# A change to a kernel

A Trainium2 kernel in raw Bass. Each change is traced through the code before it is run; then its result is given, and at the end why.

## The inputs

The reference program's inputs, by name, type and shape:

~~~text
x: float32 [16, 256, 128, 128]
L0_conv_w1: float32 [256, 256]
L0_conv_b1: float32 [256]
L0_conv_w2: float32 [256, 256]
L0_conv_b2: float32 [256]
L1_conv_attn_w1: float32 [64, 256]
L1_conv_attn_w2: float32 [256, 64]
L1_conv_refine_w: float32 [256, 1, 3, 3]
L1_conv_refine_b: float32 [256]
~~~

## The kernel

This version passes the check below. Parts that the changes do not touch are left out, as marked.

~~~python
from contextlib import ExitStack
import concourse.bass as bass
from concourse import mybir
ALU = mybir.AluOpType
ACT = mybir.ActivationFunctionType
F32 = mybir.dt.float32
AX_X = mybir.AxisListType.X
P = 128
# ... lines 9 to 16 stand in the diff
    HID = a1t.shape[1]
    GROUP = C // 32
    ROWS = 8
    CP = ROWS * W
    K = H // ROWS
    BANK = 512
# ... lines 23 to 30 stand in the diff
    x1v = x1_dram.rearrange("b (o p) n -> p (b o) n", p=P)
    with ExitStack() as ctx:
        def sb(name, shape):
            return ctx.enter_context(nc.sbuf_tensor(name, shape, F32))
        def sem(name):
            return ctx.enter_context(nc.semaphore(name))
        body = sb("body", [P, HALVES, H + 2, PITCH])
# ... lines 38 to 43 stand in the diff
        w1_s = sb("w1_s", [P, HALVES, C])
        w2_s = sb("w2_s", [P, HALVES, C])
        att1 = sb("att1", [P, HALVES, HID])
        att2 = sb("att2", [HID, C])
        taps = sb("taps", [P, HALVES, 9])
        vecs = sb("vecs", [P, 3, HALVES])
# ... lines 50 to 60 stand in the diff
        u_total = sb("u_total", [P, 4])
        h_stats = sb("h_stats", [P, HALVES, 2 * K, 6])
        h_mv = sb("h_mv", [P, HALVES, 2])
# ... lines 64 to 68 left out
        neg_pivot = sb("neg_pivot", [P, 4])
# ... lines 70 to 76 left out
        grstd = sb("grstd", [P, 4])
# ... lines 78 to 82 left out
        attn = sb("attn", [P, HALVES])
        alpha = sb("alpha", [P, HALVES])
        padk = sb("padk", [P, HALVES])
        u_neg_pivot = sb("u_neg_pivot", [P, HALVES])
# ... lines 87 to 94 left out
        ps_conv = ctx.enter_context(nc.psum_tensor("ps_conv", [P, HALVES, CP], F32))
        ps_dw = ctx.enter_context(nc.psum_tensor("ps_dw", [P, HALVES, CP], F32))
# ... lines 97 to 99 left out
        ps_at = ps_conv[:, 1, BANK:BANK + 2]
        ps_b2 = ps_dw[:, 1, 0:2]
        const_loaded = sem("const_loaded")
        const_pool = sem("const_pool")
        const_dve = sem("const_dve")
        x_loaded = [sem(f"x_loaded{q}") for q in range(2)]
        stat_loaded = [sem(f"stat_loaded{q}") for q in range(2)]
        fin_loaded = [sem(f"fin_loaded{n}") for n in range(4)]
        out_stored = [sem(f"out_stored{n}") for n in range(4)]
        spilled = [sem(f"spilled{q}") for q in range(2)]
        conv1_done = sem("conv1_done")
        h_written = sem("h_written")
        conv2_done = sem("conv2_done")
# ... lines 113 to 118 stand in the diff
        x_pivot = sem("x_pivot")
        x_summed = sem("x_summed")
        relu_done = sem("relu_done")
        leaky_done = sem("leaky_done")
        out_ready = sem("out_ready")
        h_counted = sem("h_counted")
        h_chain = sem("h_chain")
# ... lines 126 to 131 stand in the diff
        H_STEPS = ["top", "aggr0", "aggr1", "ve", "rstd", "w0", "w1", "prod", "neg", "beta"]
# ... lines 133 to 148 stand in the diff
            return ap.rearrange("p (r w) -> p r w", w=W)
        block = ctx.enter_context(nc.Block())
        @block.sync
        def _(sp):
            for dst, src in ((w1_raw[:], w1t.rearrange("(o p) n -> p o n", p=P)),
# ... lines 154 to 158 left out
                sp.dma_start(dst, src).then_inc(const_loaded, 16)
# ... lines 160 to 167 left out
            def reload_fin(b, k, j, q):
                for o in range(HALVES):
                    sp.wait_ge(out_stored[2 * q + o], 16 * (b * (K // 2) + j))
                load_fin(b, k, q)
            def conv1_streams(b, final):
                with sp.Fori(1, K // 2) as j:
                    for q in range(2):
                        k = 2 * j + q
                        sp.wait_ge(conv1_done, b * 2 * K + 2 * (k - 1))
# ... lines 177 to 179 left out
                for q in range(2):
                    sp.wait_ge(conv1_done, b * 2 * K + 2 * (K - 1 + q))
                    load_x(b, q, q)
            def spill_x1(b, k, q):
                sp.wait_ge(x1_half, b * 2 * K + 2 * (k + 1))
                for o in range(HALVES):
                    sp.dma_start(x1v[:, bass.ds(b * HALVES + o, 1), bass.ds(k * CP, CP)]
                                 .rearrange("p a (r w) -> p (a r) w", w=W),
                                 rows(o, k * ROWS + 1, ROWS)).then_inc(spilled[q], 16)
            def conv2_streams(b, last):
# ... lines 190 to 193 left out
                        load_x(b, k + 2, q)
                for q in range(2):
                    spill_x1(b, K - 2 + q, q)
# ... lines 197 to 206 stand in the diff
            conv1_streams(0, False)
            conv2_streams(0, False)
            with sp.Fori(1, B - 1) as b:
                conv1_streams(b, True)
                conv2_streams(b, False)
            conv1_streams(B - 1, True)
# ... lines 213 to 217 left out
        def _(pool):
# ... lines 219 to 235 left out
            def group_rsqrts(n, with_x):
                pool.wait_ge(g_chain, after(G_STEPS, n, "ve"))
                power(grstd[:], tmp4[:], 4).then_inc(g_chain, 1)
                if with_x:
                    pool.wait_ge(x_chain, after(X_STEPS, n, "te"))
                    power(xr[:], xs_[:], 2).then_inc(x_chain, 1)
            def u_rsqrt(b):
                pool.wait_ge(u_chain, after(U_STEPS, b, "te"))
                power(uv[:, 4, :], uv[:, 3, :], 2).then_inc(u_chain, 1)
# ... lines 245 to 258 stand in the diff
                pe.wait_ge(x_loaded[q], 16 * (b * K + j + 1))
                for o in range(HALVES):
                    if not (isinstance(b, int) and isinstance(j, int) and b == 0 and j == 0 and q == 0):
                        pe.wait_ge(h_written, b * 2 * K + 4 * j + 2 * q + o - 1)
                    for n in range(2):
                        for i in range(HALVES):
                            mm = pe.matmul(ps_conv[:, o, n * BANK:(n + 1) * BANK],
# ... lines 266 to 268 left out
                    mm.then_inc(conv1_done, 1)
            def conv1_phase(b):
                pe.wait_ge(x_chain, after(X_STEPS, b, "bias"))
                if not isinstance(b, int):
                    pe.wait_ge(a_chain, after(A_STEPS, b - 1, "sigmoid"))
# ... lines 274 to 278 left out
            def conv2_weights(b):
                pe.wait_ge(h_chain, after(H_STEPS, b, "w1"))
                for o in range(HALVES):
                    for i in range(HALVES):
# ... lines 283 to 296 stand in the diff
                mm.then_inc(conv2_done, 1)
            def dw_half(b, k, o, edge=None):
# ... lines 299 to 310 stand in the diff
                    dw_half(b, k, o, edge)
            def group_product(n, dst, src, before):
                pe.wait_ge(g_chain, after(G_STEPS, n, before))
                pe.matmul(dst, group[:], src, start=True, stop=True).then_inc(g_chain, 1)
            def x_bias(n):
                pe.wait_ge(x_chain, after(X_STEPS, n, "w1"))
                for o in range(HALVES):
                    for i in range(HALVES):
                        mm = pe.matmul(ps_b1[:, o:o + 1], w1_s[:, i, o * P:(o + 1) * P],
                                       mean[:, i:i + 1], start=i == 0, stop=i == HALVES - 1)
                mm.then_inc(x_chain, 1)
            def attention_hidden(b):
                pe.wait_ge(a_chain, after(A_STEPS, b, "pool"))
                for i in range(HALVES):
                    mm = pe.matmul(ps_hid, att1[:, i, :], pooled[:, i:i + 1],
                                   start=i == 0, stop=i == HALVES - 1)
                mm.then_inc(a_chain, 1)
            def attention_out(b):
                pe.wait_ge(a_chain, after(A_STEPS, b, "leaky"))
                for o in range(HALVES):
                    mm = pe.matmul(ps_at[:, o:o + 1], att2[:, o * P:(o + 1) * P], hidden[:],
                                   start=True, stop=True)
# ... lines 333 to 358 stand in the diff
            group_product(0, ps_gm, mean[:], "mean")
            group_product(0, ps_gq, tmp4[:], "q")
            x_bias(0)
            conv1_phase(0)
            with pe.Fori(0, B - 1) as b:
                conv2_phase(b, False)
# ... lines 365 to 367 left out
        def _(act):
            def load_stat(b, k, q, wait=None):
                if wait is not None:
                    act.wait_ge(x_summed, wait)
                act.dma_start(stat_ring[:, q], xv[:, bass.ds(b * HALVES, HALVES), bass.ds(k * CP, CP)]
                              ).then_inc(stat_loaded[q], 16)
            def store_out(b, k, q, o):
# ... lines 375 to 482 stand in the diff
                                     ).then_inc(relu_done, 1)
            def write_h(b, k, o):
                act.wait_ge(conv1_done, b * 2 * K + 2 * k + o + 1)
                nc.scalar.activation(rows(o, k * ROWS + 1, ROWS), grid(ps_conv[:, o]), ACT.Relu,
                                     bias=bias1[:, o:o + 1]).then_inc(h_written, 1)
            def final_phase(b, conv1):
# ... lines 489 to 502 left out
                act.wait_ge(u_chain, after(U_STEPS, b, "rshift"))
# ... lines 504 to 511 left out
                for o in range(HALVES):
                    store_out(b, K - 1, 1, o)
# ... lines 514 to 526 stand in the diff
            with act.Fori(0, B - 1) as b:
                conv2_phase(b, False)
                final_phase(b, True)
            conv2_phase(B - 1, True)
            final_phase(B - 1, False)
            for n in range(4):
                act.wait_ge(out_stored[n], 16 * B * (K // 2))
        @block.vector
        def _(dve):
            V = nc.vector
            def step(chain, steps, n, name, make):
                at = steps.index(name)
                if not (at == 0):
                    dve.wait_ge(chain, n * len(steps) + at)
                make().then_inc(chain, 1)
# ... lines 542 to 561 left out
            def x_steps_to_weights(n):
                s = lambda name, make: step(x_chain, X_STEPS, n, name, make)
                dve.wait_ge(g_chain, after(G_STEPS, n, "rstd"))
# ... lines 565 to 567 left out
                dve.wait_ge(x_chain, after(X_STEPS, n, "rstd"))
                V.tensor_tensor(xs_[:], xr[:], grstd[:, 0:2], ALU.mult).then_inc(x_chain, 1)
# ... lines 570 to 574 left out
                s("bias", lambda: V.tensor_tensor(bias1[:], b1c, ps_b1, ALU.subtract))
# ... lines 576 to 579 left out
            def h_steps(b):
# ... lines 581 to 583 left out
                for i in range(HALVES):
                    V.bn_aggr(h_mv[:, i, :], h_stats[:, i].rearrange("p a b -> p (a b)")
                              ).then_inc(h_chain, 1)
                s("ve", lambda: V.tensor_scalar(h_ve[:], h_mv[:, :, 1], EPS, None, ALU.add))
                for i in range(HALVES):
                    s(f"w{i}", lambda i=i: V.tensor_scalar(w2_s[:, i, :], w2_raw[:, i, :],
                                                           h_rstd[:, i:i + 1], None, ALU.mult))
                s("neg", lambda: V.tensor_tensor(neg_beta2[:], ps_b2, b2c, ALU.subtract))
                s("beta", lambda: V.tensor_scalar(beta2[:], neg_beta2[:], -1.0, None, ALU.mult))
                dve.wait_ge(h_chain, after(H_STEPS, b, "beta"))
                V.tensor_copy(add_back[:, 2:4], beta2[:])
            def write_x1(b, j, q):
# ... lines 596 to 629 stand in the diff
                s("kcols", lambda: V.tensor_tensor(k_cols[:], edge_cols[:], wide, ALU.mult))
                corners = taps[:].rearrange("p o (y x) -> p o y x", x=3)[:, :, 0:3:2, 0:3:2]
# ... lines 632 to 645 stand in the diff
                n = H - ROWS
                lr = body[:, :, 0:n, 1:W + 1:W - 1]
                s("cols", lambda: V.tensor_tensor(lr, lr, k_cols[:].unsqueeze(2).to_broadcast([P, HALVES, n, 2]), ALU.add))
                c = body[:, :, 0, 1:W + 1:W - 1]
                s("corner", lambda: V.tensor_tensor(c, c, k_corner[:, :, 0, :], ALU.subtract))
            def last_edge_steps(b, o):
                s = lambda name, make: step(u_chain, U_STEPS, b, name, make)
                r = body[:, o, H - 1, 1:W + 1]
                dve.wait_ge(u_written, b * 2 * K + 2 * (K - 1) + o + 1)
                s(f"bottom{o}", lambda: V.tensor_scalar(r, r, k_rows[:, o, 1:2], None, ALU.add))
                lr = body[:, o, H - ROWS:H, 1:W + 1:W - 1]
                s(f"cols{o}", lambda: V.tensor_tensor(lr, lr, k_cols[:, o:o + 1, :].to_broadcast([P, ROWS, 2]), ALU.add))
                c = body[:, o, H - 1, 1:W + 1:W - 1]
                s(f"corner{o}", lambda: V.tensor_tensor(c, c, k_corner[:, o, 1, :], ALU.subtract))
            def u_steps(b):
# ... lines 661 to 666 stand in the diff
                s("var", lambda: V.scalar_tensor_tensor(out=v(1), in0=u_total[:, 2:4], scalar=1.0 / NPIX,
                                                        in1=v(1), op0=ALU.mult, op1=ALU.subtract))
                s("vt", lambda: V.scalar_tensor_tensor(out=v(3), in0=v(1), scalar=0.0, in1=alpha[:],
                                                       op0=ALU.max, op1=ALU.mult))
                s("vt2", lambda: V.tensor_tensor(v(3), v(3), alpha[:], ALU.mult))
# ... lines 672 to 676 left out
                dve.wait_ge(m_chain, after(M_STEPS, b, "d"))
# ... lines 678 to 685 left out
                s("last", lambda: V.tensor_tensor(out_shift[:], v(2), beta2[:], ALU.add))
            def conv2_phase(b, last):
                write_x1(b, 0, 0)
                write_x1(b, 0, 1)
                write_x1(b, 1, 0)
                write_u(b, 0, 0, 0, 0)
                write_u(b, 0, 0, 0, 1)
                write_x1(b, 1, 1)
                write_u(b, 1, 0, 1, 0)
                write_u(b, 1, 0, 1, 1)
                with dve.Fori(2, K // 2) as j:
                    for q in range(2):
                        write_x1(b, j, q)
# ... lines 699 to 724 stand in the diff
            def make_out(b, j, q):
                at = b * 2 * K + 4 * j + 2 * q
                for o in range(HALVES):
                    dve.wait_ge(relu_done, at + o + 1)
                    V.scalar_tensor_tensor(out=grid(ps_dw[:, o]), in0=rows(o, (2 * j + q) * ROWS, ROWS),
                                           scalar=slope_scale[:, o:o + 1], in1=grid(ps_dw[:, o]),
                                           op0=ALU.mult, op1=ALU.add).then_inc(leaky_done, 1)
                for o in range(HALVES):
                    dve.wait_ge(fin_loaded[2 * q + o], 16 * (b * (K // 2) + j + 1))
                    dve.wait_ge(leaky_done, at + o + 1)
                    V.scalar_tensor_tensor(out=fin_ring[:, q, o], in0=ps_dw[:, o],
                                           scalar=out_shift[:, o:o + 1], in1=fin_ring[:, q, o],
                                           op0=ALU.add, op1=ALU.add).then_inc(out_ready, 1)
            def count_h(b, j, q):
                for o in range(HALVES):
                    dve.wait_ge(h_written, b * 2 * K + 4 * j + 2 * q + o + 1)
                    for n in range(2):
                        k2 = 4 * j + 2 * q + n
                        ins = V.bn_stats(h_stats[:, o, bass.ds(k2, 1), :].rearrange("p a b -> p (a b)"),
                                         rows(o, 2 * (2 * j + q) * BROWS + 1 + n * BROWS, BROWS))
                    ins.then_inc(h_counted, 1)
            V.memset(part[:], 0.0).then_inc(const_dve, 1)
            V.memset(neg_pivot[:, 2:4], 0.0).then_inc(const_dve, 1)
            V.memset(add_back[:], 0.0).then_inc(const_dve, 1)
            V.memset(body[:], 0.0).then_inc(const_dve, 1)
# ... lines 750 to 756 stand in the diff
                         AX_X).then_inc(const_dve, 1)
# ... lines 758 to 765 stand in the diff
            x_steps_to_weights(0)
            x_steps_to_bias(0)
            u_pivot_step(0)
            with dve.Fori(0, K // 2) as j:
# ... lines 770 to 811 left out
~~~

## The check

Each version is built for the chip and then run in the instruction-level simulator with its race detector on. The run must end, and the outputs must be finite and agree with the reference within bounds. A version can fail by a data race, a semaphore race, a deadlock, NaN or inf, wrong values, a read of memory that it has not written, or a refusal by the build. The simulator fills memory that was never written with NaN and refuses most reads of bytes that still belong to an earlier tile.

## Change 1, to the kernel above

~~~diff
--- before.py
+++ after.py
@@ -9,8 +9,13 @@
 EPS = 1e-5
 SLOPE = 0.01
 TAPS = [(dy, dx) for dy in (-1, 0, 1) for dx in (-1, 0, 1)]
-PE_TAPS = [[4, 1, 7], [4, 1, 7]]
-DVE_TAPS = [[t for t in range(9) if t not in PE_TAPS[o]] for o in range(2)]
+SUMMED_TAPS = [[0, 2, 6], [0, 2, 6]]
+PE_TAPS = [[4, 1], [4, 1, 7]]
+PE_TAIL = [[4, 1, 7, 3], [4, 1, 7, 3]]
+def rest(pe_taps):
+    return [[t for t in range(9) if t not in pe_taps[o] + SUMMED_TAPS[o]] for o in range(2)]
+DVE_TAPS, DVE_TAIL = rest(PE_TAPS), rest(PE_TAIL)
+TAIL = 2
 def conv_preact_kernel(nc, x, w1t, b1, w2t, b2, a1t, a2t, rw, rb, out):
     B, C, H, W = x.shape
     HALVES = C // P
@@ -23,8 +28,8 @@
     BROWS = BANK // W
     NPIX = H * W
     PITCH = W + 2
-    NT = [len(DVE_TAPS[o]) for o in range(HALVES)]
-    assert HALVES == 2 and CP == 2 * BANK and K % 2 == 0
+    NSUM = len(SUMMED_TAPS[0])
+    assert H == W and HALVES == 2 and CP == 2 * BANK and K % 2 == 0
     xv = x.rearrange("b (o p) h w -> p (b o) (h w)", p=P)
     ov = out.rearrange("b (o p) h w -> p (b o) (h w)", p=P)
     x1_dram = nc.dram_tensor("x1_dram", [B, C, NPIX], F32, kind="Internal").ap()
@@ -38,6 +43,8 @@
         x_ring = sb("x_ring", [P, 2, HALVES, CP])
         stat_ring = sb("stat_ring", [P, 2, HALVES, CP])
         fin_ring = sb("fin_ring", [P, 2, HALVES, CP])
+        tap_part = [fin_ring[:, o, 0] for o in range(HALVES)]
+        tap_product = [fin_ring[:, o, 1] for o in range(HALVES)]
         unused = ctx.enter_context(nc.sbuf_tensor("unused", [P, 4, CP], mybir.dt.bfloat16))
         w1_raw = sb("w1_raw", [P, HALVES, C])
         w2_raw = sb("w2_raw", [P, HALVES, C])
@@ -50,11 +57,13 @@
         b1c, b2c, rbc = (vecs[:, i, :] for i in range(3))
         ident = sb("ident", [P, P])
         group = sb("group", [P, P])
-        diag = sb("diag", [P, HALVES, max(map(len, PE_TAPS)), P])
+        diag = sb("diag", [P, HALVES, len(PE_TAIL[0]), P])
         minus_half = sb("minus_half", [P, 4])
         tap_sum = sb("tap_sum", [P, HALVES])
         edge_rows = sb("edge_rows", [P, HALVES, 2])
         edge_cols = sb("edge_cols", [P, HALVES, 2])
+        edge_weight = sb("edge_weight", [P, HALVES])
+        corner_sum = sb("corner_sum", [P, HALVES])
         part = sb("part", [P, 8, K])
         total = sb("total", [P, 8])
         u_part = sb("u_part", [P, 4, K + 2])
@@ -113,6 +122,8 @@
         x1_half = sem("x1_half")
         x1_squared = sem("x1_squared")
         dw_products = sem("dw_products")
+        tap_multiplied = sem("tap_multiplied")
+        tap_summed = sem("tap_summed")
         tap_added = sem("tap_added")
         u_written = sem("u_written")
         u_summed = sem("u_summed")
@@ -126,6 +137,7 @@
         g_chain = sem("g_chain")
         x_chain = sem("x_chain")
         a_chain = sem("a_chain")
+        k_chain = sem("k_chain")
         u_chain = sem("u_chain")
         edge_summed = sem("edge_summed")
         m_chain = sem("m_chain")
@@ -133,16 +145,27 @@
         G_STEPS = ["total", "dm", "dm2", "var", "var0", "mean", "prod", "gmean", "dev", "dev2",
                    "q", "prod2", "ve", "rstd"]
         X_STEPS = ["t", "t2", "te", "rstd", "s", "w0", "w1", "prod", "bias", "pivots", "upivot"]
-        A_STEPS = ["pool", "hid", "copy", "leaky", "att", "sigmoid", "alpha", "k", "krows", "kcols",
-                   "kcorner", "kw", "akw", "c0"]
+        K_STEPS = ["k", "krows", "kcols", "kcorner", "ksum", "kpivot", "kw"]
+        A_STEPS = ["pool", "hid", "copy", "leaky", "att", "sigmoid", "alpha", "akw", "c0"]
         U_STEPS = ["top", "cols", "corner", "bottom0", "cols0", "corner0", "bottom1", "cols1",
                    "corner1", "total", "m", "m2", "var", "vt", "vt2", "te", "rstd", "rscale", "rshift",
                    "sscale", "oshift", "last"]
         M_STEPS = ["mean", "am", "mu", "d"]
         CONST_CLEARED = 4
-        CONST_DVE = CONST_CLEARED + sum(map(len, PE_TAPS)) + 3
+        CONST_DVE = CONST_CLEARED + sum(map(len, PE_TAIL)) + 6
         def after(steps, n, name):
             return n * len(steps) + steps.index(name) + 1
+        def taps_before(b, k, o):
+            each = [len(DVE_TAPS[i]) for i in range(HALVES)]
+            tail = [len(DVE_TAIL[i]) for i in range(HALVES)]
+            whole = (K - TAIL) * sum(each)
+            if isinstance(k, int) and k >= K - TAIL:
+                return b * (whole + TAIL * sum(tail)) + whole + (k - K + TAIL) * sum(tail) + o * tail[0]
+            return b * (whole + TAIL * sum(tail)) + k * sum(each) + o * each[0]
+        def products_before(b, k, o):
+            return (b * K + k) * 2 * NSUM + o * NSUM
+        def sums_before(b, k, o):
+            return (b * K + k) * 2 * (NSUM - 1) + o * (NSUM - 1)
         def rows(o, first, count, c0=1, cn=W):
             return body[:, o, bass.ds(first, count), c0:c0 + cn]
         def grid(ap):
@@ -197,10 +220,8 @@
                     if not last:
                         load_x(b + 1, q, q)
                 for q in range(2):
+                    sp.wait_ge(tap_added, taps_before(b, K - 1, q) + 1)
                     sp.wait_ge(spilled[q], 32 * (b + 1) * (K // 2))
-                    for o in range(HALVES):
-                        if not (isinstance(b, int) and b == 0):
-                            sp.wait_ge(out_stored[2 * q + o], 16 * b * (K // 2))
                     load_fin(b, q, q)
             for q in range(2):
                 load_x(0, q, q)
@@ -245,14 +266,27 @@
             def h_rsqrt(b):
                 pool.wait_ge(h_chain, after(H_STEPS, b, "ve"))
                 power(h_rstd[:], h_ve[:], 2).then_inc(h_chain, 1)
+            def sum_taps(b, k, o):
+                for m in range(1, NSUM):
+                    pool.wait_ge(tap_multiplied, products_before(b, k, o) + m + 1)
+                    if m > 1:
+                        pool.wait_ge(tap_summed, sums_before(b, k, o) + m - 1)
+                    nc.gpsimd.tensor_tensor(tap_part[o], tap_part[o], tap_product[o], ALU.add
+                                            ).then_inc(tap_summed, 1)
+            def conv2_phase(b, with_x):
+                with pool.Fori(0, K - 1) as k:
+                    for o in range(HALVES):
+                        sum_taps(b, k, o)
+                sum_taps(b, K - 1, 0)
+                group_rsqrts(b + 1, with_x)
+                sum_taps(b, K - 1, 1)
+                u_rsqrt(b)
             group_rsqrts(0, True)
             h_rsqrt(0)
             with pool.Fori(0, B - 1) as b:
-                group_rsqrts(b + 1, True)
-                u_rsqrt(b)
+                conv2_phase(b, True)
                 h_rsqrt(b + 1)
-            group_rsqrts(B, False)
-            u_rsqrt(B - 1)
+            conv2_phase(B - 1, False)
         @block.tensor
         def _(pe):
             def conv1_chunk(b, j, q):
@@ -283,14 +317,18 @@
                         mm = pe.matmul(ps_b2[:, o:o + 1], w2_s[:, i, o * P:(o + 1) * P],
                                        h_mv[:, i, 0:1], start=i == 0, stop=i == HALVES - 1)
                 mm.then_inc(h_chain, 1)
-            def conv2_chunk(b, j, q, first=False):
-                k = 2 * j + q
-                if not first:
-                    pe.wait_ge(x1_half, b * 2 * K + 2 * k)
-                for o in range(HALVES):
+            def conv2_chunk(b, k):
+                ps = ps_dw if isinstance(k, int) and k == 1 else ps_conv
+                for o in range(HALVES):
+                    if isinstance(k, int) and k == 1:
+                        pe.wait_ge(h_chain, after(H_STEPS, b, "neg"))
+                    elif isinstance(k, int) and k == 2:
+                        pe.wait_ge(x1_half, b * 2 * K + o + 1)
+                    elif not (isinstance(k, int) and k == 0):
+                        pe.wait_ge(x1_half, b * 2 * K + 2 * k + o - 1)
                     for n in range(2):
                         for i in range(HALVES):
-                            mm = pe.matmul(ps_conv[:, o, n * BANK:(n + 1) * BANK],
+                            mm = pe.matmul(ps[:, o, n * BANK:(n + 1) * BANK],
                                            w2_s[:, i, o * P:(o + 1) * P],
                                            rows(i, k * ROWS + 1 + n * BROWS, BROWS),
                                            start=i == 0, stop=i == HALVES - 1)
@@ -299,12 +337,13 @@
                 pe.wait_ge(x1_half, b * 2 * K + 2 * (k + (1 if edge == "last" else 2)))
                 if edge != "first":
                     pe.wait_ge(u_written, b * 2 * K + 2 * k + o - 1)
+                mine = PE_TAIL[o] if isinstance(k, int) and k >= K - TAIL else PE_TAPS[o]
                 for n in range(2):
-                    for m, t in enumerate(PE_TAPS[o]):
+                    for m, t in enumerate(mine):
                         dy, dx = TAPS[t]
                         mm = pe.matmul(ps_dw[:, o, n * BANK:(n + 1) * BANK], diag[:, o, m],
                                        rows(o, k * ROWS + 1 + dy + n * BROWS, BROWS, 1 + dx),
-                                       start=m == 0, stop=m == len(PE_TAPS[o]) - 1)
+                                       start=m == 0, stop=m == len(mine) - 1)
                 mm.then_inc(dw_products, 1)
             def dw_chunk(b, k, edge=None):
                 for o in range(HALVES):
@@ -333,26 +372,24 @@
                 mm.then_inc(a_chain, 1)
             def conv2_phase(b, last):
                 conv2_weights(b)
-                conv2_chunk(b, 0, 0, first=True)
-                conv2_chunk(b, 0, 1)
-                conv2_chunk(b, 1, 0)
+                for k in range(3):
+                    conv2_chunk(b, k)
                 dw_chunk(b, 0, "first")
-                conv2_chunk(b, 1, 1)
+                conv2_chunk(b, 3)
                 dw_chunk(b, 1)
-                with pe.Fori(2, K // 2) as j:
-                    for q in range(2):
-                        conv2_chunk(b, j, q)
-                        dw_chunk(b, 2 * j + q - 2)
+                with pe.Fori(4, K) as k:
+                    conv2_chunk(b, k)
+                    dw_chunk(b, k - 2)
                 dw_half(b, K - 2, 0)
                 group_product(b + 1, ps_gm, mean[:], "mean")
+                dw_half(b, K - 2, 1)
                 group_product(b + 1, ps_gq, tmp4[:], "q")
-                dw_half(b, K - 2, 1)
+                dw_half(b, K - 1, 0, "last")
                 if not last:
                     x_bias(b + 1)
                 attention_hidden(b)
-                dw_half(b, K - 1, 0, "last")
+                dw_half(b, K - 1, 1, "last")
                 attention_out(b)
-                dw_half(b, K - 1, 1, "last")
             pe.wait_ge(const_pool, 6)
             pe.wait_ge(const_loaded, 16 * 8)
             pe.wait_ge(const_dve, CONST_DVE)
@@ -375,108 +412,130 @@
                 act.wait_ge(out_ready, b * 2 * K + 2 * k + o + 1)
                 act.dma_start(ov[:, bass.ds(b * HALVES + o, 1), bass.ds(k * CP, CP)],
                               fin_ring[:, q, o:o + 1]).then_inc(out_stored[2 * q + o], 16)
-            def x_sums(b, j, q, freed=None):
-                act.wait_ge(stat_loaded[q], 16 * (b * (K // 2) + j + 1))
-                k = 2 * j + q
-                if freed is None:
-                    nc.scalar.mul(neg_pivot[:, 0:2], stat_ring[:, 0, :, 0], -1.0).then_inc(x_pivot, 1)
-                    act.wait_ge(x_pivot, b + 1)
-                for o in range(HALVES):
-                    src = stat_ring[:, q, o, :]
-                    if freed is not None:
-                        freed(o)
-                    nc.scalar.activation(unused[:, 2 + o], src, ACT.Identity,
-                                         accum_out=part[:, o, bass.ds(k, 1)])
-                    nc.scalar.activation(src, src, ACT.Square,
-                                         bias=neg_pivot[:, o:o + 1],
-                                         accum_out=part[:, 4 + o, bass.ds(k, 1)]).then_inc(x_summed, 1)
             def after_x(b, k, o):
-                act.wait_ge(x_summed, b * 2 * K + 2 * k + o + 1)
+                act.wait_ge(x_summed, b * 4 * K + 4 * k + HALVES + o + 1)
             def after_u(b, k, o):
                 act.wait_ge(u_summed, b * 2 * K + 2 * k + o + 1)
             def after_x1(b, k, o):
                 act.wait_ge(x1_squared, b * 2 * K + 2 * k + o + 1)
-            def x1_squares(b, k, freed):
-                for o in range(HALVES):
-                    act.wait_ge(x1_half, b * 2 * K + 2 * k + o + 1)
+            def x_pivots(b):
+                act.wait_ge(stat_loaded[0], 16 * (b * (K // 2) + 1))
+                nc.scalar.mul(neg_pivot[:, 0:2], stat_ring[:, 0, :, 0], -1.0).then_inc(x_pivot, 1)
+                act.wait_ge(x_pivot, b + 1)
+            def x_sums(b, j, q):
+                act.wait_ge(stat_loaded[q], 16 * (b * (K // 2) + j + 1))
+                for o in range(HALVES):
+                    src = stat_ring[:, q, o, :]
+                    nc.scalar.activation(src, src, ACT.Identity,
+                                         accum_out=part[:, o, bass.ds(2 * j + q, 1)]
+                                         ).then_inc(x_summed, 1)
+            def x_squares(b, j, q, freed=None):
+                k = 2 * j + q
+                for o in range(HALVES):
+                    act.wait_ge(x_summed, b * 4 * K + 4 * k + o + 1)
                     if freed is not None:
                         freed(o)
+                    nc.scalar.activation(unused[:, 2 + o], stat_ring[:, q, o, :], ACT.Square,
+                                         bias=neg_pivot[:, o:o + 1],
+                                         accum_out=part[:, 4 + o, bass.ds(k, 1)]).then_inc(x_summed, 1)
+            def x1_squares(b, k):
+                for o in range(HALVES):
+                    act.wait_ge(x1_half, b * 2 * K + 2 * k + o + 1)
+                    if not (isinstance(k, int) and k == 0):
+                        after_x1(b, k - 1, o)
                     nc.scalar.activation(grid(unused[:, o]), rows(o, k * ROWS + 1, ROWS), ACT.Square,
                                          bias=neg_pivot[:, 2 + o:3 + o],
                                          accum_out=part[:, 6 + o, bass.ds(k, 1)]).then_inc(x1_squared, 1)
-            def u_sums(b, k, freed, skip_top=0):
+            def u_squares(b, k, freed, skip_top=0):
                 n = ROWS - skip_top
                 for o in range(HALVES):
                     act.wait_ge(u_written, b * 2 * K + 2 * k + o + 1)
                     freed(o)
-                    src = rows(o, k * ROWS + skip_top, n, 2, W - 2)
-                    for m, func in enumerate((ACT.Identity, ACT.Square)):
-                        dst = unused[:, 2 * (1 - o) + m]
-                        made = nc.scalar.activation(grid(dst)[:, 0:n, 0:W - 2], src, func,
-                                                    bias=u_neg_pivot[:, o:o + 1],
-                                                    accum_out=u_part[:, 2 * m + o, bass.ds(k, 1)])
-                    made.then_inc(u_summed, 1)
+                    nc.scalar.activation(grid(unused[:, 2 + o])[:, 0:n, 0:W - 2],
+                                         rows(o, k * ROWS + skip_top, n, 2, W - 2), ACT.Square,
+                                         bias=u_neg_pivot[:, o:o + 1],
+                                         accum_out=u_part[:, 2 + o, bass.ds(k, 1)]
+                                         ).then_inc(u_summed, 1)
+            def multiply_taps(b, k, o, numbers):
+                for m in numbers:
+                    dy, dx = TAPS[SUMMED_TAPS[o][m]]
+                    if m == 0:
+                        if not (isinstance(k, int) and k == K - 1):
+                            act.wait_ge(x1_half, b * 2 * K + 2 * (k + 1) + o + 1)
+                        if not (isinstance(k, int) and k == 0):
+                            act.wait_ge(tap_added, taps_before(b, k - 1, o) + 1)
+                        else:
+                            for n in range(2):
+                                act.wait_ge(out_stored[2 * o + n], 16 * b * (K // 2))
+                    if m > 1:
+                        act.wait_ge(tap_summed, sums_before(b, k, o) + m - 1)
+                    nc.scalar.activation(grid(tap_part[o] if m == 0 else tap_product[o]),
+                                         rows(o, k * ROWS + 1 + dy, ROWS, 1 + dx), ACT.Copy,
+                                         scale=taps[:, o, SUMMED_TAPS[o][m]:SUMMED_TAPS[o][m] + 1]
+                                         ).then_inc(tap_multiplied, 1)
             def conv2_phase(b, last):
-                def u_freed(k):
-                    def freed(o):
-                        if o == 1:
-                            after_x1(b, k + 3, 1)
-                        elif not last:
-                            after_x(b + 1, k + 2, 1)
-                        elif not isinstance(k, int):
-                            after_u(b, k - 1, 0)
-                    return freed
-                def x_sums_next(j, q, freed):
+                def step(k, j, q, u_k, freed_u, skip_top=0, multiply=True):
+                    x1_squares(b, k)
+                    if multiply:
+                        multiply_taps(b, k - 1, 0, [0, 1])
+                    if u_k is not None:
+                        u_squares(b, u_k, freed_u, skip_top)
+                    if multiply:
+                        multiply_taps(b, k - 1, 0, range(2, NSUM))
                     if not last:
-                        x_sums(b + 1, j, q, freed)
+                        x_sums(b + 1, j, q)
+                    if multiply:
+                        multiply_taps(b, k - 1, 1, [0, 1])
+                    if not last:
+                        x_squares(b + 1, j, q, (lambda o: after_u(b, u_k, o)) if u_k is not None else
+                                  (lambda o: after_x(b + 1, k - 1, o)) if k else None)
+                    if multiply:
+                        multiply_taps(b, k - 1, 1, range(2, NSUM))
                 if not last:
                     for q in range(2):
-                        load_stat(b + 1, q, q, (b + 1) * 2 * K)
-                x1_squares(b, 0, None)
-                x_sums_next(0, 0, None)
-                x_sums_next(0, 1, lambda o: after_x(b + 1, 0, o))
-                x1_squares(b, 1, lambda o: after_x1(b, 0, o))
+                        load_stat(b + 1, q, q, (b + 1) * 4 * K)
+                    x_pivots(b + 1)
+                step(0, 0, 0, None, None, multiply=False)
                 if not last:
-                    for q in range(2):
-                        load_stat(b + 1, 2 + q, q, (b + 1) * 2 * K + 2 * (q + 1))
-                x1_squares(b, 2, lambda o: after_x1(b, 1, o))
-                x_sums_next(1, 0, lambda o: after_x(b + 1, 1, o))
-                x1_squares(b, 3, lambda o: after_x1(b, 2, o))
-                u_sums(b, 0, u_freed(0), skip_top=1)
-                x_sums_next(1, 1, lambda o: after_u(b, 0, 0))
+                    load_stat(b + 1, 2, 0, (b + 1) * 4 * K + 4)
+                step(1, 0, 1, None, None)
+                if not last:
+                    load_stat(b + 1, 3, 1, (b + 1) * 4 * K + 8)
+                step(2, 1, 0, None, None)
+                step(3, 1, 1, 0, lambda o: None if last else after_x(b + 1, 2, o), skip_top=1)
                 with act.Fori(2, K // 2) as j:
                     for q in range(2):
                         k = 2 * j + q
                         if not last:
-                            load_stat(b + 1, k, q, (b + 1) * 2 * K + 2 * (k - 1))
-                        x1_squares(b, k, lambda o: after_u(b, k - 4, 1))
-                        u_sums(b, k - 3, u_freed(k - 3))
-                        x_sums_next(j, q, lambda o: after_u(b, k - 3, 0))
-                u_sums(b, K - 3, lambda o: after_x(b + 1, K - 1, 1) if o == 0 and not last
-                       else after_u(b, K - 4, o))
-                u_sums(b, K - 2, lambda o: after_u(b, K - 3, o))
-                act.wait_ge(a_chain, after(A_STEPS, b, "att"))
-                nc.scalar.activation(attn[:], ps_at, ACT.Sigmoid).then_inc(a_chain, 1)
+                            load_stat(b + 1, k, q, (b + 1) * 4 * K + 4 * (k - 1))
+                        step(k, j, q, k - 3, lambda o: after_u(b, k - 4, o) if last
+                             else after_x(b + 1, k - 1, o))
+                multiply_taps(b, K - 1, 0, [0, 1])
+                u_squares(b, K - 3, lambda o: after_u(b, K - 4, o) if last
+                          else after_x(b + 1, K - 1, o))
+                multiply_taps(b, K - 1, 0, range(2, NSUM))
+                multiply_taps(b, K - 1, 1, [0, 1])
+                u_squares(b, K - 2, lambda o: after_u(b, K - 3, o))
+                multiply_taps(b, K - 1, 1, range(2, NSUM))
                 act.wait_ge(u_chain, after(U_STEPS, b, "corner"))
                 after_u(b, K - 2, 1)
                 for o in range(HALVES):
                     top = rows(o, 0, 1)
                     left_right = body[:, o, 1:H - ROWS, 1:W + 1:W - 1]
                     for n, (src, r, w) in enumerate(((top, 1, W), (left_right, H - ROWS - 1, 2))):
-                        for m, func in enumerate((ACT.Identity, ACT.Square)):
-                            dst = unused[:, 2 * n + m, o * 2 * W:o * 2 * W + r * w]
-                            made = nc.scalar.activation(dst.rearrange("p (r w) -> p r w", w=w), src, func,
-                                                        bias=u_neg_pivot[:, o:o + 1],
-                                                        accum_out=u_part[:, 2 * m + o, K + n:K + n + 1])
+                        dst = unused[:, 2 + n, o * 2 * W:o * 2 * W + r * w]
+                        made = nc.scalar.activation(dst.rearrange("p (r w) -> p r w", w=w), src,
+                                                    ACT.Square, bias=u_neg_pivot[:, o:o + 1],
+                                                    accum_out=u_part[:, 2 + o, K + n:K + n + 1])
                 made.then_inc(edge_summed, 1)
+                act.wait_ge(a_chain, after(A_STEPS, b, "att"))
+                nc.scalar.activation(attn[:], ps_at, ACT.Sigmoid).then_inc(a_chain, 1)
                 act.wait_ge(edge_summed, b + 1)
                 for o in range(HALVES):
                     act.wait_ge(u_chain, after(U_STEPS, b, f"corner{o}"))
-                    for m, func in enumerate((ACT.Identity, ACT.Square)):
-                        made = nc.scalar.activation(grid(unused[:, 2 * o + m]), rows(o, H - ROWS, ROWS),
-                                                    func, bias=u_neg_pivot[:, o:o + 1],
-                                                    accum_out=u_part[:, 2 * m + o, K - 1:K])
-                    made.then_inc(u_summed, 1)
+                    nc.scalar.activation(grid(unused[:, 2 + o]), rows(o, H - ROWS, ROWS),
+                                         ACT.Square, bias=u_neg_pivot[:, o:o + 1],
+                                         accum_out=u_part[:, 2 + o, K - 1:K]).then_inc(u_summed, 1)
             def relu_u(b, k, o):
                 nc.scalar.activation(grid(ps_dw[:, o]), rows(o, k * ROWS, ROWS), ACT.Relu,
                                      bias=relu_shift[:, o:o + 1], scale=relu_scale[:, o:o + 1]
@@ -514,13 +573,17 @@
             act.wait_ge(const_dve, CONST_CLEARED)
             for q in range(2):
                 load_stat(0, q, q)
+            x_pivots(0)
             x_sums(0, 0, 0)
-            x_sums(0, 0, 1, lambda o: after_x(0, 0, o))
+            x_squares(0, 0, 0)
+            x_sums(0, 0, 1)
+            x_squares(0, 0, 1, lambda o: after_x(0, 0, o))
             with act.Fori(1, K // 2) as j:
                 for q in range(2):
-                    load_stat(0, 2 * j + q, q, 2 * (2 * j + q - 1))
+                    load_stat(0, 2 * j + q, q, 4 * (2 * j + q - 1))
                 for q in range(2):
-                    x_sums(0, j, q, lambda o: after_x(0, 2 * j + q - 1, o))
+                    x_sums(0, j, q)
+                    x_squares(0, j, q, lambda o: after_x(0, 2 * j + q - 1, o))
             with act.Fori(0, K) as k:
                 for o in range(HALVES):
                     write_h(0, k, o)
@@ -596,34 +659,41 @@
                 k = 2 * j + q
                 dve.wait_ge(conv2_done, b * K + k + 1)
                 dve.wait_ge(x_loaded[q], 16 * (b * K + K // 2 + j + 1))
-                for o in range(HALVES):
-                    V.scalar_tensor_tensor(out=rows(o, k * ROWS + 1, ROWS), in0=grid(ps_conv[:, o]),
+                ps = ps_dw if isinstance(k, int) and k == 1 else ps_conv
+                for o in range(HALVES):
+                    V.scalar_tensor_tensor(out=rows(o, k * ROWS + 1, ROWS), in0=grid(ps[:, o]),
                                            scalar=neg_beta2[:, o:o + 1], in1=grid(x_ring[:, q, o]),
                                            op0=ALU.max, op1=ALU.add,
                                            accum_out=part[:, 2 + o, bass.ds(k, 1)]).then_inc(x1_half, 1)
             def write_u(b, k, j, q, o):
                 dve.wait_ge(dw_products, b * 2 * K + 2 * k + o + 1)
-                dve.wait_ge(x1_squared, b * 2 * K + 2 * k + o + 1)
-                dve.wait_ge(spilled[q], 32 * (b * (K // 2) + j + 1))
-                before = o * (NT[0] - 1)
-                for m, t in enumerate(DVE_TAPS[o]):
+                dve.wait_ge(tap_summed, sums_before(b, k, o) + NSUM - 1)
+                V.tensor_tensor(ps_dw[:, o], ps_dw[:, o], tap_part[o], ALU.add).then_inc(tap_added, 1)
+                mine = DVE_TAIL[o] if isinstance(k, int) and k >= K - TAIL else DVE_TAPS[o]
+                for m, t in enumerate(mine):
                     dy, dx = TAPS[t]
-                    final = m == NT[o] - 1
-                    if m > 0:
-                        dve.wait_ge(tap_added, (b * K + k) * (NT[0] + NT[1] - 2) + before + m)
-                    ins = V.scalar_tensor_tensor(
-                        out=rows(o, k * ROWS, ROWS) if final else grid(ps_dw[:, o]),
-                        in0=rows(o, k * ROWS + 1 + dy, ROWS, 1 + dx), scalar=taps[:, o, t:t + 1],
-                        in1=grid(ps_dw[:, o]), op0=ALU.mult, op1=ALU.add)
-                    ins.then_inc(u_written if final else tap_added, 1)
+                    src = rows(o, k * ROWS + 1 + dy, ROWS, 1 + dx)
+                    if m == len(mine) - 1:
+                        dve.wait_ge(x1_squared, b * 2 * K + 2 * k + o + 1)
+                        dve.wait_ge(spilled[q], 32 * (b * (K // 2) + j + 1))
+                    dve.wait_ge(tap_added, taps_before(b, k, o) + m + 1)
+                    if m == len(mine) - 1:
+                        V.scalar_tensor_tensor(out=rows(o, k * ROWS, ROWS), in0=src,
+                                               scalar=taps[:, o, t:t + 1], in1=grid(ps_dw[:, o]),
+                                               op0=ALU.mult, op1=ALU.add,
+                                               accum_out=u_part[:, o, bass.ds(k, 1)]
+                                               ).then_inc(u_written, 1)
+                    else:
+                        V.scalar_tensor_tensor(out=grid(ps_dw[:, o]), in0=src,
+                                               scalar=taps[:, o, t:t + 1], in1=grid(ps_dw[:, o]),
+                                               op0=ALU.mult, op1=ALU.add).then_inc(tap_added, 1)
             def hidden_steps(b):
                 s = lambda name, make: step(a_chain, A_STEPS, b, name, make)
                 s("copy", lambda: V.tensor_copy(hidden_raw[:], ps_hid))
                 s("leaky", lambda: V.scalar_tensor_tensor(out=hidden[:], in0=hidden_raw[:], scalar=SLOPE,
                                                           in1=hidden_raw[:], op0=ALU.mult, op1=ALU.max))
-            def a_steps_to_end(b):
-                s = lambda name, make: step(a_chain, A_STEPS, b, name, make)
-                s("alpha", lambda: V.tensor_tensor(alpha[:], attn[:], grstd[:, 2:4], ALU.mult))
+            def k_steps(b):
+                s = lambda name, make: step(k_chain, K_STEPS, b, name, make)
                 s("k", lambda: V.tensor_tensor(padk[:], gmean[:, 2:4], beta2[:], ALU.subtract))
                 wide = padk[:].unsqueeze(2).to_broadcast([P, HALVES, 2])
                 s("krows", lambda: V.tensor_tensor(k_rows[:], edge_rows[:], wide, ALU.mult))
@@ -632,14 +702,20 @@
                 s("kcorner", lambda: V.tensor_tensor(
                     k_corner[:], corners,
                     padk[:].unsqueeze(2).unsqueeze(3).to_broadcast([P, HALVES, 2, 2]), ALU.mult))
+                s("ksum", lambda: V.tensor_tensor(u_part[:, 0:2, K], padk[:], edge_weight[:], ALU.mult))
+                s("kpivot", lambda: V.tensor_scalar(u_part[:, 0:2, K + 1], u_neg_pivot[:],
+                                                    float(NPIX), None, ALU.mult))
                 s("kw", lambda: V.tensor_tensor(v(5), padk[:], tap_sum[:], ALU.mult))
+            def a_steps_to_end(b):
+                s = lambda name, make: step(a_chain, A_STEPS, b, name, make)
+                s("alpha", lambda: V.tensor_tensor(alpha[:], attn[:], grstd[:, 2:4], ALU.mult))
                 s("akw", lambda: V.tensor_tensor(v(5), v(5), alpha[:], ALU.mult))
                 s("c0", lambda: V.tensor_tensor(v(5), rbc, v(5), ALU.subtract))
             def v(i):
                 return uv[:, i, :]
             def edge_steps(b):
                 s = lambda name, make: step(u_chain, U_STEPS, b, name, make)
-                dve.wait_ge(a_chain, after(A_STEPS, b, "c0"))
+                dve.wait_ge(k_chain, after(K_STEPS, b, "kw"))
                 dve.wait_ge(u_summed, b * 2 * K + 2 * (K - 1))
                 t = body[:, :, 0, 1:W + 1]
                 s("top", lambda: V.tensor_tensor(t, t, k_rows[:, :, 0:1].to_broadcast([P, HALVES, W]), ALU.add))
@@ -661,6 +737,7 @@
                 s = lambda name, make: step(u_chain, U_STEPS, b, name, make)
                 side = lambda name, make: step(m_chain, M_STEPS, b, name, make)
                 dve.wait_ge(u_summed, (b + 1) * 2 * K)
+                dve.wait_ge(a_chain, after(A_STEPS, b, "c0"))
                 s("total", lambda: V.reduce_sum(u_total[:], u_part[:], AX_X))
                 s("m", lambda: V.tensor_scalar(v(0), u_total[:, 0:2], 1.0 / NPIX, None, ALU.mult))
                 s("m2", lambda: V.tensor_tensor(v(1), v(0), v(0), ALU.mult))
@@ -699,26 +776,27 @@
                         for o in range(HALVES):
                             write_u(b, 2 * j + q - 2, j - 1, q, o)
                 dve.wait_ge(x1_squared, (b + 1) * 2 * K)
-                dve.wait_ge(x_summed, (b + 2) * 2 * K if not last else B * 2 * K)
+                dve.wait_ge(x_summed, (b + 2) * 4 * K if not last else B * 4 * K)
                 g_steps_to_mean(b + 1)
+                write_u(b, K - 2, K // 2 - 1, 0, 0)
                 g_steps_to_q(b + 1)
+                k_steps(b)
+                write_u(b, K - 2, K // 2 - 1, 0, 1)
                 g_steps_to_ve(b + 1)
-                write_u(b, K - 2, K // 2 - 1, 0, 0)
                 dve.wait_ge(g_chain, after(G_STEPS, b + 1, "rstd"))
                 step(a_chain, A_STEPS, b, "pool",
                      lambda: V.tensor_tensor(pooled[:], dev[:, 2:4], grstd[:, 2:4], ALU.mult))
                 if not last:
                     x_steps_to_weights(b + 1)
-                write_u(b, K - 2, K // 2 - 1, 0, 1)
+                write_u(b, K - 1, K // 2 - 1, 1, 0)
                 hidden_steps(b)
                 if not last:
                     x_steps_to_bias(b + 1)
-                write_u(b, K - 1, K // 2 - 1, 1, 0)
-                a_steps_to_end(b)
                 edge_steps(b)
                 last_edge_steps(b, 0)
                 write_u(b, K - 1, K // 2 - 1, 1, 1)
                 last_edge_steps(b, 1)
+                a_steps_to_end(b)
                 u_steps(b)
                 if not last:
                     u_pivot_step(b + 1)
@@ -750,7 +828,7 @@
             dve.wait_ge(const_loaded, 16 * 8)
             dve.wait_ge(const_pool, 6)
             for o in range(HALVES):
-                for m, t in enumerate(PE_TAPS[o]):
+                for m, t in enumerate(PE_TAIL[o]):
                     V.tensor_scalar(diag[:, o, m, :], ident[:], taps[:, o, t:t + 1], None, ALU.mult
                                     ).then_inc(const_dve, 1)
             V.reduce_sum(edge_rows[:], taps[:].rearrange("p o (y x) -> p o y x", x=3)[:, :, 0:3:2, :],
@@ -758,8 +836,20 @@
             V.reduce_sum(edge_cols[:], taps[:].rearrange("p o (y x) -> p o x y", x=3)[:, :, 0:3:2, :],
                          AX_X).then_inc(const_dve, 1)
             V.reduce_sum(tap_sum[:], taps[:], AX_X).then_inc(const_dve, 1)
-            dve.wait_ge(const_dve, CONST_DVE)
-            dve.wait_ge(x_summed, 2 * K)
+            for o in range(HALVES):
+                V.reduce_sum(corner_sum[:, o:o + 1],
+                             taps[:, o].rearrange("p (y x) -> p y x", x=3)[:, 0:3:2, 0:3:2],
+                             mybir.AxisListType.XY).then_inc(const_dve, 1)
+            dve.wait_ge(const_dve, CONST_DVE - 1)
+            V.tensor_tensor(edge_weight[:], edge_rows[:, :, 0], edge_rows[:, :, 1], ALU.add).then_inc(const_dve, 1)
+            for i in range(2):
+                dve.wait_ge(const_dve, CONST_DVE + i)
+                V.tensor_tensor(edge_weight[:], edge_weight[:], edge_cols[:, :, i], ALU.add).then_inc(const_dve, 1)
+            dve.wait_ge(const_dve, CONST_DVE + 2)
+            V.scalar_tensor_tensor(out=edge_weight[:], in0=edge_weight[:], scalar=float(W), in1=corner_sum[:],
+                                   op0=ALU.mult, op1=ALU.subtract).then_inc(const_dve, 1)
+            dve.wait_ge(const_dve, CONST_DVE + 3)
+            dve.wait_ge(x_summed, 4 * K)
             g_steps_to_mean(0)
             g_steps_to_q(0)
             g_steps_to_ve(0)
~~~

### Trace

1. Hunks in order.
   - Constants: nine taps split into SUMMED, PE and DVE, with tail lists for the last two chunks.
   - Asserts: H == W.
   - `tap_part`/`tap_product` alias `fin_ring`.
   - `diag` grows to four; `edge_weight`, `corner_sum` are new.
   - New semaphores `tap_multiplied`, `tap_summed`, `k_chain`.
   - K_STEPS leaves A_STEPS; CONST_DVE and the counting helpers.
   - SP: `load_fin` waits on `tap_added`, out_stored waits removed.
   - Pool: `sum_taps` added.
   - PE: chunk 1 goes to `ps_dw`; tail taps; reordered ending.
   - ACT: x sums split from squares, `multiply_taps`, u sums dropped.
   - DVE: `write_u` adds `tap_part` and accumulates `u_part`; k steps, reordered ending, constants.

2. Taps. SUMMED is 0,2,6. PE 4,1 leaves DVE 3,5,7,8 for o=0; PE 4,1,7 leaves 3,5,8 for o=1. The tail PE 4,1,7,3 leaves 5,8. Each set of nine is covered once. `diag` follows PE_TAIL order, and both PE_TAPS lists are its prefixes, so `diag[:, o, m]` is the right tap.

3. Constants. 4 clears + 8 diagonals + edge_rows, edge_cols, tap_sum + 2 corners = 17 = CONST_DVE - 1 (4+8+6 = 18). The adds then wait 17, 18, 19 and the final one 20, giving 21, which is `CONST_DVE + 3`. PE waits 18, after the diagonals. Counts agree.

4. Size. CP = 1024 forces W = H = 128, K = 16. `diag` adds 1 KiB and the rest is bytes; the total cannot be formed from the printed lines.

5. Do `tap_added` counts match? Each half adds one for the `tap_part` add and len-1 for non-final taps: 4 and 3, tail 2 and 2. `taps_before` uses 7 per chunk for K-2 chunks, then 4. Register k reaches only K-3 in `write_u`; K-2 and K-1 are Python ints. In ACT, `multiply_taps(b, k - 1, ...)` asks for `taps_before(b, k-2, o)`, at most K-3. Exact.

6. Is the product buffer reused too early? For m=0,1 ACT waits until DVE's add of the previous chunk completed, which itself waited `sums_before + NSUM - 1`, so Pool has read everything. For m=2 it waits one Pool sum. Pool's first sum waits products +2, its second +3 and its own `tap_summed` +1; the Trainium skill's warning about Pool cores not ordering each other is met by that wait.

7. Does `fin_ring` aliasing collide with DMA? At k=0 ACT waits `out_stored[2 * o + n]` for both slots of `fin_ring[:, o]`, the full multiple of 16. At the end `load_fin(b,q,q)` fills `fin_ring[:, q]`, i.e. part and product of half q, after `taps_before(b, K - 1, q) + 1`, the last read. The removed SP waits are carried through ACT, Pool and DVE.

8. Body hazards. u chunk k occupies rows 8k..8k+7; taps of k read 8k..8k+9. `write_u(k-1)` stops at 8k-1. The final write of k waits `tap_summed`, `dw_products`, `x1_squared` and `spilled`; the latter two merely moved to the only instruction that writes body. ACT waits `x1_half` for chunk k+1. Who clears body row 0 between images is in left-out lines; PE tap 1 already reads it behind the same `x1_half`.

9. `ps_dw` as conv2 output. Chunk 1 waits "neg", DVE's read of `ps_b2`. Chunk 2 waits x1_half o+1 (chunk 0 read), chunk 3 waits 5+o, chunk 2's half. `dw_half(b,0)` waits x1_half 4, so `ps_dw` has been read. Halves are two banks each, so PE and DVE on opposite halves do not collide.

10. x_summed order per chunk: sum0, sum1, square0, square1. `x_squares` waits 4k+o+1, `after_x` 4k+2+o+1. Loads wait 4 for chunk 2, 8 for chunk 3, 4(k-1) later: chunk k-2 finished. `x_pivots` waits its own increment before the in-place Identity rewrites column 0. It now precedes `x1_squares(0)`, but every earlier `write_h` followed conv1, which follows "bias", so the g steps have read the old pivots.

11. `unused` slots. Step 3 waits after_x of chunk 2; the last image has no x writers there. Steps from 4 wait chunk k-1 x squares, or u squares k-4 in the last image. Edge squares follow `after_u(b, K - 2, 1)`; 2·119 = 238 fits in 256. Closed.

12. Can the start deadlock? ACT step 1 needs x1 chunk 1, and DVE makes x1 0,1,2 before `write_u(0)`. Step 2's multiply needs the first add of u 0, fed by step 1. DVE's x1 chunk 3 follows u 0; PE places chunk 3 after dw 0. A middle trip k=4 needs x1 chunk 4 and the add of chunk 2, both ahead on DVE without step 4's results beyond x1.

13. Can the ending? DVE's `x_summed` wait is met by step K-1, which needs only u K-3. Then mean, u(K-2,0), q, k steps, u(K-2,1), ve. PE alternates identically: dw, mean product, dw, q product. Pool's `sum_taps(K-1,0)` before rsqrt needs the add of (K-2,0), already passed. After rsqrt DVE does weights and u(K-1,0); PE has dw(K-1,0) before x_bias. ACT's last product needs Pool's (K-1,1) sum, after rsqrt, before `edge_steps`. Sigmoid needs att after dw(K-1,1), which waits u(K-2,1); alpha comes last. No cycle.

14. Are the sums right? `u_part[:, o, k]` totals u over full width before edge terms. Edge total is W·(both rows + both columns) minus four corners, times padk, since H = W: `edge_weight`. Shift is NPIX·u_neg_pivot. Slots K and K+1 hold these; the squares of the edge pixels are still taken after corrections. "total" waits all `u_summed` and c0.

15. Operands. Pool touches SBUF only; the DVE add has one PSUM input. ACT Copy takes a [P,1] scale, which the Trainium skill's activation page gives as a per-partition operand.

16. No printed line breaks. The riskiest new access is the DMA into `fin_ring` over tap scratch, closed by `taps_before(b, K - 1, q) + 1`. The forecast is a pass, with residual doubt over left-out lines.

Verdict before the run: it passes the check (chance of passing: 77 in 100).

### Result

The version passed the check.

## Why change 1 passed

A near version failed with a data race:

~~~text
RaceCondition: Single-core race (core 0)
WRITE(stat_ring) without proper synchronization with prior op WRITE(stat_ring) that updates stat_loaded0 to 176, but this WRITE only waited on stat_loaded0 >= 160. Both are SDMA packets (numbered per (queue, engine) ring, over the whole run, in the order their producers registered them): prior is packets on HWDGE queue of Activation (qActDynamicHW) engines 0,1,2,3,4,5,6,7,8,9,10,11,12,13,14,15 (#20 on engine 0); current is packets on HWDGE queue of Activation (qActDynamicHW) engines 0,1,2,3,4,5,6,7,8,9,10,11,12,13,14,15 (#21 on engine 0): same ring (engine 0), but no packet from #20 up to (not [cut]
[cut]
~~~

From that version to this one:

~~~diff
--- before.py
+++ after.py
@@ -503,6 +503,4 @@
                     load_stat(b + 1, 3, 1, (b + 1) * 4 * K + 8)
                 step(2, 1, 0, None, None)
-                if not last:
-                    load_stat(b + 1, 4, 0, (b + 1) * 4 * K + 12)
                 step(3, 1, 1, 0, lambda o: None if last else after_x(b + 1, 2, o), skip_top=1)
                 with act.Fori(2, K // 2) as j:
@@ -510,8 +508,5 @@
                         k = 2 * j + q
                         if not last:
-                            if q == 1:
-                                load_stat(b + 1, k, q, (b + 1) * 4 * K + 4 * (k - 1))
-                            else:
-                                load_stat(b + 1, k, q, (b + 1) * 4 * K + 4 * (k - 1))
+                            load_stat(b + 1, k, q, (b + 1) * 4 * K + 4 * (k - 1))
                         step(k, j, q, k - 3, lambda o: after_u(b, k - 4, o) if last
                              else after_x(b + 1, k - 1, o))
~~~

Each `stat_ring` slot must be read out before it is refilled, and each chunk must be loaded once. CP = 1024 and H == W give K = 16. In image 1 (b = 0), slot 0's loads raise `stat_loaded[0]` from 128 to 144 (chunk 0) and 160 (chunk 2). `x_sums(b + 1, 1, 0)` waits for 160. The loop's `load_stat(b + 1, k, q, (b + 1) * 4 * K + 4 * (k - 1))` at k = 4 waits `x_summed` 64 + 12 = 76, when chunks 0 to 2 are summed and squared, so the slot is free.

The near version also issued `load_stat(b + 1, 4, 0, (b + 1) * 4 * K + 12)` before step 3, and its loop loaded chunk 4 again under the same wait of 76. The first copy raises the semaphore to 176. Before the second, nothing had waited beyond 160, which is what the message says: updates to 176, "only waited on stat_loaded0 >= 160". Packets #20 and #21 fit: 16 loads of image 0 and four of image 1 come first, if counted from zero. Two DMAs on one queue are not ordered, as the Trainium skill's DMA page states. Removing the early load leaves one writer per trip; merging the two identical branches alters nothing.

The trace in hindsight. The forecast was right. Step 10 decided the place that the near version broke: its load waits "4 for chunk 2, 8 for chunk 3, 4(k-1) later" recount correctly. It did not spell out that each chunk is loaded exactly once, which is the fact the near version violated. Step 4's space total and step 8's clearing of body row 0 rested on left-out lines; the result settles both for the simulator and the build, as it does the `fin_ring` aliasing named in step 16. Behaviour on a chip: not run.

To carry over. When loads into a ring slot are hoisted ahead of a loop, list every load per chunk and compare each with the highest semaphore value waited for before it. A second load under the same wait is an unordered DMA write.
